# Residual add moved from the Vector engine to accumulating GpSimd DMAs, with a two-slot `part` buffer and per-slot `added` semaphores

A Trainium2 kernel in raw Bass, reviewed for correctness before it was run.

## The reference

~~~python
import numpy as np
import jax
import jax.numpy as jnp
def _softmax(x, axis=-1):
    return jax.nn.softmax(x, axis=axis)
def _gelu(x):
    return jax.nn.gelu(x, approximate=True)
def _silu(x):
    return jax.nn.silu(x)
def _sigmoid(x):
    return jax.nn.sigmoid(x)
def _layernorm(x, axis=-1, eps=1e-5):
    m = jnp.mean(x, axis=axis, keepdims=True)
    v = jnp.var(x, axis=axis, keepdims=True)
    return (x - m) / jnp.sqrt(v + eps)
def _scatter_add(tgt, idx, src, axis=0):
    return tgt.at[idx].add(src)
def _segment_sum(src, seg, n):
    return jax.ops.segment_sum(src, seg, n)
kernel_name = 'mk_conv_preact_d1_conv_nchw192_834165'
def setup_inputs(seed: int = 0):
    np.random.seed(seed)
    _w = jnp.asarray
    def _rec_inputs():
        import jax
        import jax.numpy as jnp
        _gk = jax.random.key(seed)
        x = -0.000357 + 1 * jax.random.normal(jax.random.fold_in(_gk, 1), (32, 192, 56, 56), jnp.float32)
        return x
    x = _rec_inputs()
    def _L0_conv_setup():
        import jax, jax.numpy as jnp
        import numpy as np
        B, CIN, H, W = (32, 192, 56, 56)
        COUT, K, PAD, STRIDE = (192, 3, 1, 1)
        key = jax.random.key(seed)
        k1, k2 = jax.random.split(key, 2)
        x = jax.random.normal(k1, (B, CIN, H, W), dtype=jnp.float32)
        weight = jax.random.normal(k2, (COUT, CIN * K * K), dtype=jnp.float32) * 0.02
        bias = jnp.zeros((COUT,), dtype=jnp.float32)
        return {'x': x, 'weight': weight, 'bias': bias}
    _L0_conv_all = _L0_conv_setup()
    _L0_conv_in = {k: v for k, v in _L0_conv_all.items() if k in ('weight', 'bias', )}
    del _L0_conv_all
    return {
        "x": x,
        "L0_conv_weight": _L0_conv_in["weight"],
        "L0_conv_bias": _L0_conv_in["bias"],
    }
def reference(x, L0_conv_weight, L0_conv_bias):
    import jax
    import jax.numpy as jnp
    def _L0_conv_ref(x, weight, bias):
        import jax, jax.numpy as jnp
        import numpy as np
        B, CIN, H, W = (32, 192, 56, 56)
        COUT, K, PAD, STRIDE = (192, 3, 1, 1)
        xp = jnp.pad(x, ((0, 0), (0, 0), (PAD, PAD), (PAD, PAD)))
        Bn, C, Hp, Wp = xp.shape
        Ho = (Hp - K) // STRIDE + 1
        Wo = (Wp - K) // STRIDE + 1
        patches = jnp.stack([xp[:, :, i:i + Ho * STRIDE:STRIDE, j:j + Wo * STRIDE:STRIDE] for i in range(K) for j in range(K)], axis=2)
        cols = patches.reshape(Bn, C * K * K, Ho * Wo)
        out = jnp.einsum('bkl,ok->bol', cols, weight) + bias[None, :, None]
        return out.reshape(Bn, COUT, Ho, Wo)
    def _gn(v, G=32, eps=1e-5):
        B_, C_, H_, W_ = v.shape
        g = v.reshape(B_, G, C_ // G, H_, W_)
        m = jnp.mean(g, axis=(2, 3, 4), keepdims=True)
        s = jnp.var(g, axis=(2, 3, 4), keepdims=True)
        return ((g - m) / jnp.sqrt(s + eps)).reshape(v.shape)
    def _ln_c(v, eps=1e-6):
        m = jnp.mean(v, axis=1, keepdims=True)
        s = jnp.var(v, axis=1, keepdims=True)
        return (v - m) / jnp.sqrt(s + eps)
    def _ln_t(v, eps=1e-5):
        m = jnp.mean(v, axis=-1, keepdims=True)
        s = jnp.var(v, axis=-1, keepdims=True)
        return (v - m) / jnp.sqrt(s + eps)
    def _to_tokens(v):
        B_, C_, H_, W_ = v.shape
        return v.reshape(B_, C_, H_ * W_).transpose(0, 2, 1)
    def _from_tokens(t, like):
        B_, C_, H_, W_ = like.shape
        return t.transpose(0, 2, 1).reshape(B_, C_, H_, W_)
    x = x + _L0_conv_ref(_gn(x), L0_conv_weight, L0_conv_bias)
    return x
_drawn_inputs = setup_inputs
def setup_inputs(seed=0):
    import zlib
    import numpy as np
    out = dict(_drawn_inputs(seed))
    spreads = {'L0_conv_bias': (0.0, 0.1)}
    factors = {}
    for name, (base, spread) in spreads.items():
        noise = np.random.default_rng([zlib.crc32(name.encode()), seed]).standard_normal(out[name].shape)
        drawn = base * np.exp(spread * noise) if base else spread * noise
        out[name] = jnp.asarray(drawn.astype(out[name].dtype))
    for name, factor in factors.items():
        out[name] = (out[name] * factor).astype(out[name].dtype)
    return out
~~~

## The kernel before

This version passed the check below.

~~~python
from contextlib import ExitStack
import numpy as np
import concourse.bass as bass
from concourse import mybir
F32 = mybir.dt.float32
F16 = mybir.dt.float16
BF16 = mybir.dt.bfloat16
I32 = mybir.dt.int32
ALU = mybir.AluOpType
ACT = mybir.ActivationFunctionType
AX = mybir.AxisListType
P = 128
IMAGES, CH, H, W = 32, 192, 56, 56
REST = CH - P
GROUPS, EPS = 32, 1e-5
PER_GROUP = CH // GROUPS
KX = 3
TAPS = 3 * KX
PAIRS = IMAGES // 2
OUT = 4
POINTS = OUT + 2
TILES = (4, 4, 3, 3)
STEPS = len(TILES)
FIRST_ROW = [OUT * sum(TILES[:j]) for j in range(STEPS)]
MAXT = max(TILES)
WP = W + 2
assert OUT * sum(TILES) == H
SLOT = {1: 0, 3: 1, 2: 2, 4: 3, 0: 4, 5: 5}
BANKS = POINTS // 2
A, B, R = 0, 1, 2
V_SCALE = 32.0
U_SCALE = 2.0 ** 14
LEAST = 2.0 ** -100
EXPONENT = 0x7F800000
PROLOGUE = [(R, 0), (A, 0), (B, 0), (R, 1)]
LEAD = len(PROLOGUE)
def group_matrices():
    a = np.arange(P) // PER_GROUP
    r = (P + np.arange(P) % REST) // PER_GROUP
    image = np.arange(P) // REST
    aa = a[:, None] == a[None]
    ra = r[:, None] == a[None]
    ar = a[:, None] == r[None]
    rr = (r[:, None] == r[None]) & (image[:, None] == image[None])
    mats = [aa, ra & (image[:, None] == 0), ra & (image[:, None] == 1),
            ar & (image[None] == 0), ar & (image[None] == 1), rr]
    return (np.stack(mats, axis=1) / PER_GROUP).astype(np.float32)
AA, RA0, RA1, AR0, AR1, RR = range(6)
def preact_conv(nc, x, w_rows, w_cols, bias, matrices, identity, out):
    with ExitStack() as ctx:
        def sb(name, shape, dt=F32):
            return ctx.enter_context(nc.sbuf_tensor(name, shape, dt))
        def sem(name):
            return ctx.enter_context(nc.semaphore(name))
        xt = sb("xt", [P, 2, 3, H, W])
        norm = sb("norm", [P, 2, OUT * MAXT + 2, W])
        diff = sb("diff", [P, MAXT, OUT, W])
        quad = sb("quad", [P, MAXT, 2, W])
        v = sb("v", [P, MAXT, POINTS, W])
        va = sb("va", [P, 2, 2, 2, MAXT, POINTS, WP], F16)
        vr = sb("vr", [P, 2, MAXT, POINTS, WP], F16)
        st = sb("st", [P, 2, 2, 2, MAXT, POINTS, WP], F16)
        m13 = sb("m13", [P, 2, 2 * MAXT * W])
        sums = sb("sums", [P, 2, 2 * MAXT * W])
        difs = sb("difs", [P, 2, 2 * MAXT * W])
        part = sb("part", [P, MAXT, OUT, W])
        ua = sb("ua", [P, 2, POINTS, KX, CH], F16)
        ur = sb("ur", [P, POINTS, KX, CH], F16)
        ul = sb("ul", [P, POINTS, CH], F16)
        us = sb("us", [P, POINTS, CH], F16)
        mats = sb("mats", [P, 6, P])
        ident = sb("ident", [P, P])
        ones = sb("ones", [P, P])
        biases = sb("biases", [P, 2])
        unscale = sb("unscale", [P, 2])
        minus = sb("minus", [P, 2])
        scales = sb("scales", [P, 6, 2])
        diag = sb("diag", [P, 2, P])
        row_scale = sb("row_scale", [P, CH])
        unread = sb("unread", [P, H * W], BF16)
        total = sb("total", [P, 3])
        neg_mean = sb("neg_mean", [P, 3])
        squares = sb("squares", [P, 3])
        ch_mean = sb("ch_mean", [P, 3])
        ch_var = sb("ch_var", [P, 3])
        mean = sb("mean", [P, 3])
        dev = sb("dev", [P, 3])
        spread = sb("spread", [P, 3])
        ve = sb("ve", [P, 3])
        sd = sb("sd", [P, 3])
        r0 = sb("r0", [P, 3])
        r1 = sb("r1", [P, 3])
        rstd = sb("rstd", [P, 2, 3])
        shift = sb("shift", [P, 2, 3])
        flat = xt[:, 1, :, :, :].rearrange("p u h w -> p (u h w)")
        WIDE = TAPS * CH
        wr = [flat[:, i * WIDE:(i + 1) * WIDE] for i in (0, 1)]
        wc = [flat[:, i * WIDE:(i + 1) * WIDE].rearrange("p (i k o) -> p i k o", i=3, k=KX)
              for i in (2, 3)]
        FU = POINTS * KX * CH
        assert FU == 2 * WIDE
        u = flat[:, 0:FU].rearrange("p (s k o) -> p s k o", s=POINTS, k=KX)
        low_rest = flat[:, 4 * WIDE:4 * WIDE + FU // 2].bitcast(F16)\
            .rearrange("p (s k o) -> p s k o", s=POINTS, k=KX)
        ps = ctx.enter_context(nc.psum_tensor("ps", [P, 8, 512], F32))
        STAT = 2 * BANKS
        x_loaded = [[sem(f"x_loaded{p}{t}") for t in range(3)] for p in range(2)]
        rows_loaded = sem("rows_loaded")
        cols_loaded = sem("cols_loaded")
        const_loaded = sem("const_loaded")
        cleared = sem("cleared")
        set_dve = sem("set_dve")
        diag_ready = sem("diag_ready")
        spread_out = sem("spread_out")
        weights_ready = sem("weights_ready")
        summed = sem("summed")
        moments_in = sem("moments_in")
        moments_out = sem("moments_out")
        var_ready = sem("var_ready")
        sd_ready = sem("sd_ready")
        stat_dve = sem("stat_dve")
        rstd_ready = sem("rstd_ready")
        sp_passed = sem("sp_passed")
        edged = sem("edged")
        normed = sem("normed")
        diffed = sem("diffed")
        v_ready = sem("v_ready")
        high_ready = sem("high_ready")
        low_ready = [sem(f"low_ready{t}") for t in range(3)]
        stacked = [sem("stacked0"), sem("stacked1")]
        products = sem("products")
        m13_ready = sem("m13_ready")
        halves = sem("halves")
        combined = sem("combined")
        residual = sem("residual")
        finished = sem("finished")
        y_stored = [sem("y_stored0"), sem("y_stored1")]
        STACK_INC = 8 * 16
        UNIT_INC = [16, 16, 32]
        PAIR_STORED = STEPS * sum(UNIT_INC)
        FREE = 2
        CREDIT = 16
        def outside(j):
            return (j == 0) + (j == STEPS - 1)
        def edges_before(j, t):
            order = [(R, 0), (A, 0), (B, 0), (R, 1), (A, 1), (B, 1), (R, 2), (A, 2), (B, 2), (R, 3), (A, 3), (B, 3)]
            return sum(outside(jj) for _, jj in order[:order.index((t, j)) + 1])
        block = ctx.enter_context(nc.Block())
        @block.sync
        def _(sp):
            def load(first, par):
                for t in (A, B):
                    sp.dma_start(xt[:, par, t], x[bass.ds(first + t, 1), 0:P].rearrange("n c h w -> (n c) h w"))\
                      .then_inc(x_loaded[par][t], 16)
                for i in (0, 1):
                    sp.dma_start(xt[i * REST:(i + 1) * REST, par, R],
                                 x[bass.ds(first + i, 1), P:CH].rearrange("n c h w -> (n c) h w"))\
                      .then_inc(x_loaded[par][R], 16)
            def store(first, par, t, j):
                rows = slice(FIRST_ROW[j], FIRST_ROW[j] + OUT * TILES[j])
                if t != R:
                    sp.dma_start(out[bass.ds(first + t, 1), 0:P, rows].rearrange("n c h w -> (n c) h w"),
                                 xt[:, par, t, rows]).then_inc(y_stored[par], 16)
                else:
                    for i in (0, 1):
                        sp.dma_start(out[bass.ds(first + i, 1), P:CH, rows].rearrange("n c h w -> (n c) h w"),
                                     xt[i * REST:(i + 1) * REST, par, t, rows]).then_inc(y_stored[par], 16)
            def stack(j, sp_):
                n = TILES[j] * POINTS * WP
                for i in (0, 1):
                    mine = slice(i * REST, (i + 1) * REST)
                    high = vr[mine, 0].rearrange("p t s c -> p (t s c)")
                    low = vr[mine, 1].rearrange("p t s c -> p (t s c)")
                    s1 = st[:, sp_, i, 0].rearrange("p t s c -> p (t s c)")
                    s2 = st[:, sp_, i, 1].rearrange("p t s c -> p (t s c)")
                    sp.dma_start(s1[0:REST, 0:n], high[:, 0:n]).then_inc(stacked[sp_], 16)
                    sp.dma_start(s1[REST:P, 0:n], low[:, 0:n]).then_inc(stacked[sp_], 16)
                    sp.dma_start(s2[0:REST, 0:n], high[:, 0:n]).then_inc(stacked[sp_], 16)
                    sp.dma_start(s2[REST:P, 0:n - 1], high[:, 1:n]).then_inc(stacked[sp_], 16)
            sp.dma_start(wr[0], w_rows[0:P]).then_inc(rows_loaded, 16)
            for i in (0, 1):
                sp.dma_start(wr[1][i * REST:(i + 1) * REST], w_rows[P:CH]).then_inc(rows_loaded, 16)
            sp.dma_start(mats[:], matrices).then_inc(const_loaded, 16)
            sp.dma_start(ident[:], identity).then_inc(const_loaded, 16)
            sp.dma_start(biases[:, 0:1], bias[0:P]).then_inc(const_loaded, 16)
            for i in (0, 1):
                sp.dma_start(biases[i * REST:(i + 1) * REST, 1:2], bias[P:CH]).then_inc(const_loaded, 16)
            load(0, 0)
            sp.dma_start(wc[0], w_cols[0:P]).then_inc(cols_loaded, 16)
            for i in (0, 1):
                sp.dma_start(wc[1][i * REST:(i + 1) * REST], w_cols[P:CH]).then_inc(cols_loaded, 16)
            for par in (0, 1):
                sp.sem_inc(y_stored[par], CREDIT)
            for k in (0, 1):
                sp.wait_ge(low_ready[R], k + 1)
                stack(k, k % 2)
            sp.wait_ge(weights_ready, 1)
            def body(m, last=False):
                for par in (0, 1):
                    final = last and par == 1
                    first = 4 * m + 2 * par
                    if not final:
                        sp.wait_ge(y_stored[1 - par], PAIR_STORED * (m + par) + CREDIT)
                        sp.sem_inc(sp_passed, 1)
                        load(first + 2, 1 - par)
                    for j in range(STEPS):
                        k = 8 * m + 4 * par + j
                        for t in (A, B, R):
                            sp.wait_ge(finished, 3 * k + t + 1 + FREE)
                            sp.sem_inc(sp_passed, 1)
                            store(first, par, t, j)
                        if not (final and j >= 2):
                            sp.wait_ge(low_ready[R], k + 3)
                            sp.sem_inc(sp_passed, 1)
                            sp.wait_ge(products, 3 * BANKS * (k + 1))
                            stack((j + 2) % STEPS, j % 2)
            with sp.Fori(0, PAIRS // 2 - 1) as m:
                body(m)
            body(PAIRS // 2 - 1, last=True)
            for par in (0, 1):
                sp.wait_ge(y_stored[par], PAIR_STORED * PAIRS // 2 + CREDIT)
        @block.tensor
        def _(pe):
            def average(rnd):
                src = (ch_mean, spread)[rnd]
                terms = [(A, [(AA, A), (RA0, R)]), (B, [(AA, B), (RA1, R)]), (R, [(AR0, A), (AR1, B), (RR, R)])]
                for t, parts in terms:
                    for i, (mat, s) in enumerate(parts):
                        mm = nc.tensor.matmul(ps[:, STAT + rnd, t:t + 1], mats[:, mat], src[:, s:s + 1],
                                              start=(i == 0), stop=(i == len(parts) - 1))
                mm.then_inc(moments_out, 1)
            def bank_of_products(b, g_par, t, j):
                n, kp = TILES[j], j % 2
                images = (t,) if t != R else (0, 1)
                couts = slice(0, P) if t != R else slice(P, CH)
                for s in (2 * b, 2 * b + 1):
                    at_cols = slice((s % 2) * n * W, (s % 2 + 1) * n * W)
                    def parts(i, part, kx):
                        return va[:, kp, i, part, 0:n, s, kx:kx + W]
                    def stacks(i, which, kx):
                        return st[:, kp, i, which, 0:n, s, kx:kx + W]
                    terms = []
                    for kx in range(KX):
                        terms += [(ua[:, 0, s, kx, couts], parts, 0, kx),
                                  (ua[:, 1, s, kx, couts], parts, 0, kx),
                                  (ua[:, 0, s, kx, couts], parts, 1, kx)]
                    terms += [(ur[:, s, kx, couts], stacks, 0, kx) for kx in range(KX)]
                    terms += [(ul[:, s, couts], stacks, 0, KX - 1), (us[:, s, couts], stacks, 1, 0)]
                    for i_term, (lhs, tile_of, which, kx) in enumerate(terms):
                        for i in images:
                            at = slice(0, P) if t != R else slice(i * REST, (i + 1) * REST)
                            mm = nc.tensor.matmul(ps[at, BANKS * g_par + b, at_cols], lhs, tile_of(i, which, kx),
                                                  start=(i_term == 0), stop=(i_term == len(terms) - 1))
                mm.then_inc(products, 1)
            pe.wait_ge(const_loaded, 80)
            pe.wait_ge(cleared, 1)
            pe.wait_ge(diag_ready, 1)
            nc.tensor.matmul(ps[:, 0, 0:P], ones[:], diag[:, 0], start=True, stop=True)
            nc.tensor.matmul(ps[:, 1, 0:REST], ones[0:REST], diag[0:REST, 1, 0:REST], start=True, stop=True)\
              .then_inc(spread_out, 1)
            for rnd in (0, 1):
                pe.wait_ge(moments_in, rnd + 1)
                average(rnd)
            pe.wait_ge(weights_ready, 1)
            def body(n, last=False):
                for j in range(STEPS):
                    k = STEPS * n + j
                    for t in (A, B, R):
                        g_par = (j + t) % 2
                        if t != R:
                            pe.wait_ge(low_ready[t], k + 1)
                        if t == A:
                            pe.wait_ge(stacked[j % 2], STACK_INC * (2 * n + j // 2 + 1))
                        for b in range(BANKS):
                            rnd = {(2, B, 0): 0, (2, R, 0): 1}.get((j, t, b))
                            if rnd is not None and not last:
                                pe.wait_ge(moments_in, 2 * n + 3 + rnd)
                                average(rnd)
                            pe.wait_ge((m13_ready, halves, finished)[b], 3 * k + t + 1)
                            bank_of_products(b, g_par, t, j)
            with pe.Fori(0, PAIRS - 1) as n:
                body(n)
            body(PAIRS - 1, last=True)
        @block.scalar
        def _(act):
            SUM_STEPS = 7
            def x_flat(par, t):
                return xt[:, par, t].rearrange("p h w -> p (h w)")
            def sum_x(p, par, t, m):
                act.wait_ge(x_loaded[par][t], UNIT_INC[t] * (m + 1))
                if not (isinstance(p, int) and p == 0 and t == A):
                    act.wait_ge(summed, SUM_STEPS * p + t)
                nc.scalar.activation(unread[:], x_flat(par, t), ACT.Copy, accum_out=total[:, t:t + 1])\
                  .then_inc(summed, 1)
            def negate_means(p):
                act.wait_ge(summed, SUM_STEPS * p + 3)
                nc.scalar.mul(neg_mean[:], total[:], -1.0 / (H * W)).then_inc(summed, 1)
            def sum_squares(p, par, t):
                act.wait_ge(summed, SUM_STEPS * p + 4 + t)
                nc.scalar.activation(unread[:], x_flat(par, t), ACT.Square, bias=neg_mean[:, t:t + 1],
                                     accum_out=squares[:, t:t + 1]).then_inc(summed, 1)
            def deviation(p):
                act.wait_ge(var_ready, p + 1)
                nc.scalar.activation(sd[:], ve[:], ACT.Sqrt).then_inc(sd_ready, 1)
            def normalise(q_par, t, par, j):
                first, n = FIRST_ROW[j] - 1, OUT * TILES[j] + 2
                top, bottom = max(first, 0), min(first + n, H)
                nc.scalar.activation(norm[:, q_par, top - first:bottom - first], xt[:, par, t, top:bottom],
                                     ACT.Identity, bias=shift[:, par, t:t + 1], scale=rstd[:, par, t:t + 1])\
                  .then_inc(normed, 1)
            def high(q, t, j):
                n = TILES[j]
                act.wait_ge(v_ready, q + 1)
                to = va[:, j % 2, t, 0, 0:n] if t != R else vr[:, 0, 0:n]
                nc.scalar.copy(to[:, :, :, 1:1 + W].rearrange("p t s c -> p (t s) c"),
                               v[:, 0:n].rearrange("p t s c -> p (t s) c")).then_inc(high_ready, 1)
            for t in (A, B, R):
                sum_x(0, 0, t, 0)
            negate_means(0)
            for t in (A, B, R):
                sum_squares(0, 0, t)
            deviation(0)
            act.wait_ge(cleared, 3)
            act.wait_ge(const_loaded, 80)
            act.wait_ge(rstd_ready, 1)
            normalise(0, R, 0, 0)
            following = PROLOGUE[1:] + [(A, 1)]
            for q, (t, k) in enumerate(PROLOGUE):
                if q:
                    act.wait_ge(v_ready, q)
                nt, nk = following[q]
                normalise((q + 1) % 2, nt, 0, nk)
                if (t, k) == (R, 1):
                    act.wait_ge(stacked[0], STACK_INC)
                high(q, t, k)
            def m1_m3(k, j, t):
                n, g_par, c = TILES[j] * W, (j + t) % 2, t // 2
                act.wait_ge(products, BANKS * (3 * k + t) + 1)
                act.wait_ge(halves, 3 * k + t + 1)
                bank = ps[:, BANKS * g_par]
                nc.scalar.activation(m13[:, g_par, 0:n], bank[:, 0:n], ACT.Identity,
                                     bias=biases[:, c:c + 1], scale=unscale[:, c:c + 1])
                nc.scalar.mul(m13[:, g_par, n:2 * n], bank[:, n:2 * n], unscale[:, c:c + 1])\
                  .then_inc(m13_ready, 1)
            act.wait_ge(weights_ready, 1)
            m1_m3(0, 0, A)
            def body(m, last=False):
                for par in (0, 1):
                    final = last and par == 1
                    p, p_par = 2 * m + par + 1, 1 - par
                    for j in range(STEPS):
                        k = 8 * m + 4 * par + j
                        for t in (A, B, R):
                            if (j, t) == (2, B) and not final:
                                deviation(p)
                            ahead = {A: 1, B: 1, R: 2}[t]
                            if not (final and j + ahead >= STEPS):
                                if t == R:
                                    act.wait_ge(stacked[(j + 1) % 2],
                                                STACK_INC * (4 * m + 2 * par + (j + 1) // 2 + 1))
                                high(LEAD + 3 * k + t, t, (j + ahead) % STEPS)
                            if t != R:
                                m1_m3(k, j, t + 1)
                            elif not (final and j == STEPS - 1):
                                m1_m3(k + 1, (j + 1) % STEPS, A)
                            nt, nj = (t + 1) % 3, j + {A: 1, B: 2, R: 2}[t]
                            if (j, t) == (2, B) and not final:
                                act.wait_ge(rstd_ready, p + 1)
                            if not (final and nj >= STEPS):
                                normalise((LEAD + j + t + 1) % 2, nt, (par + nj // STEPS) % 2, nj % STEPS)
                            if final:
                                continue
                            if (j, t) == (0, B):
                                sum_x(p, p_par, A, m + par)
                            if (j, t) == (0, R):
                                sum_x(p, p_par, B, m + par)
                                sum_x(p, p_par, R, m + par)
                            if (j, t) == (1, A):
                                negate_means(p)
                                sum_squares(p, p_par, A)
                            if (j, t) == (1, B):
                                sum_squares(p, p_par, B)
                                sum_squares(p, p_par, R)
            with act.Fori(0, PAIRS // 2 - 1) as m:
                body(m)
            body(PAIRS // 2 - 1, last=True)
        @block.vector
        def _(dve):
            setup_steps = [0]
            def link(ins):
                setup_steps[0] += 1
                ins.then_inc(set_dve, 1)
                dve.wait_ge(set_dve, setup_steps[0])
            CHAIN = 13
            def link_stat(ins, p, i):
                ins.then_inc(stat_dve, 1)
                dve.wait_ge(stat_dve, CHAIN * p + i)
            def channel_moments(p):
                dve.wait_ge(summed, 7 * p + 7)
                link_stat(nc.vector.tensor_scalar(ch_mean[:], neg_mean[:], -1.0, None, ALU.mult), p, 1)
                link_stat(nc.vector.tensor_scalar(ch_var[:], squares[:], 1.0 / (H * W), None, ALU.mult), p, 2)
                dve.sem_inc(moments_in, 1)
            def group_mean(p):
                dve.wait_ge(moments_out, 2 * p + 1)
                link_stat(nc.vector.tensor_copy(mean[:], ps[:, STAT, 0:3]), p, 3)
                link_stat(nc.vector.tensor_tensor(dev[:], ch_mean[:], mean[:], ALU.subtract), p, 4)
                link_stat(nc.vector.tensor_tensor(dev[:], dev[:], dev[:], ALU.mult), p, 5)
                link_stat(nc.vector.tensor_tensor(spread[:], dev[:], ch_var[:], ALU.add), p, 6)
                dve.sem_inc(moments_in, 1)
            def group_var(p):
                dve.wait_ge(moments_out, 2 * p + 2)
                link_stat(nc.vector.tensor_scalar(ve[:], ps[:, STAT + 1, 0:3], EPS, None, ALU.add), p, 7)
                dve.sem_inc(var_ready, 1)
            def group_rstd(p, par):
                dve.wait_ge(sd_ready, p + 1)
                link_stat(nc.vector.reciprocal(r0[:], sd[:]), p, 8)
                link_stat(nc.vector.tensor_tensor(r1[:], ve[:], r0[:], ALU.mult), p, 9)
                link_stat(nc.vector.scalar_tensor_tensor(r1[:], r1[:], -0.5, r0[:], ALU.mult, ALU.mult), p, 10)
                link_stat(nc.vector.tensor_scalar(r1[:], r1[:], V_SCALE, 1.5 * V_SCALE, ALU.mult, ALU.add), p, 11)
                link_stat(nc.vector.tensor_tensor(rstd[:, par], r0[:], r1[:], ALU.mult), p, 12)
                link_stat(nc.vector.scalar_tensor_tensor(shift[:, par], mean[:], -1.0, rstd[:, par],
                                                         ALU.mult, ALU.mult), p, 13)
                dve.sem_inc(rstd_ready, 1)
            def set_edges(q_par, j):
                if j == 0:
                    nc.vector.memset(norm[:, q_par, 0], 0.0).then_inc(edged, 1)
                if j == STEPS - 1:
                    nc.vector.memset(norm[:, q_par, OUT * TILES[j] + 1], 0.0).then_inc(edged, 1)
            def differences(q, q_par, j, p, t):
                n = TILES[j]
                dve.wait_ge(normed, q + 1)
                if outside(j):
                    dve.wait_ge(edged, 6 * p + edges_before(j, t))
                g = norm[:, q_par]
                nc.vector.tensor_tensor(diff[:, 0:n].rearrange("p t i c -> p (t i c)"),
                                        g[:, 2:OUT * n + 2].rearrange("p h c -> p (h c)"),
                                        g[:, 0:OUT * n].rearrange("p h c -> p (h c)"), ALU.subtract)
                d12 = g[:, 1:1 + OUT * n].rearrange("p (t i) c -> p t (i c)", i=OUT)[:, :, 0:2 * W]
                d34 = g[:, 1:1 + OUT * n].rearrange("p (t i) c -> p t (i c)", i=OUT)[:, :, 2 * W:4 * W]
                nc.vector.scalar_tensor_tensor(quad[:, 0:n].rearrange("p t i c -> p t (i c)"), d12, -4.0, d34,
                                               ALU.mult, ALU.add).then_inc(diffed, 1)
            def transform(q, j):
                n = TILES[j]
                dve.wait_ge(diffed, q + 1)
                d01 = diff[:, 0:n, 0:2].rearrange("p t i c -> p t (i c)")
                d23 = diff[:, 0:n, 2:4].rearrange("p t i c -> p t (i c)")
                nc.vector.scalar_tensor_tensor(v[:, 0:n, 4:6].rearrange("p t i c -> p t (i c)"), d01, -4.0, d23,
                                               ALU.mult, ALU.add)
                for i, f in ((3, 2.0), (4, -2.0)):
                    nc.vector.scalar_tensor_tensor(v[:, 0:n, SLOT[i]], diff[:, 0:n, 1], f, diff[:, 0:n, 2],
                                                   ALU.mult, ALU.add)
                nc.vector.tensor_tensor(v[:, 0:n, SLOT[1]], quad[:, 0:n, 1], quad[:, 0:n, 0], ALU.add)
                nc.vector.tensor_tensor(v[:, 0:n, SLOT[2]], quad[:, 0:n, 1], quad[:, 0:n, 0], ALU.subtract)\
                  .then_inc(v_ready, 1)
            def low(q, t, j):
                n = TILES[j]
                dve.wait_ge(high_ready, q + 1)
                src = va[:, j % 2, t] if t != R else vr
                view = lambda part_: src[:, part_, 0:n, :, 1:1 + W].rearrange("p t s c -> p (t s) c")
                nc.vector.tensor_tensor(view(1), v[:, 0:n].rearrange("p t s c -> p (t s) c"), view(0),
                                        ALU.subtract).then_inc(low_ready[t], 1)
            def form_halves(k, t, g_par, j):
                n, c = 2 * TILES[j] * W, t // 2
                dve.wait_ge(m13_ready, 3 * k + t + 1 + FREE)
                dve.wait_ge(products, 3 * BANKS * k + BANKS * t + 2)
                m24 = ps[:, BANKS * g_par + 1, 0:n]
                nc.vector.scalar_tensor_tensor(sums[:, g_par, 0:n], m24, unscale[:, c:c + 1], m13[:, g_par, 0:n],
                                               ALU.mult, ALU.add)
                nc.vector.scalar_tensor_tensor(difs[:, g_par, 0:n], m24, minus[:, c:c + 1], m13[:, g_par, 0:n],
                                               ALU.mult, ALU.add).then_inc(halves, 1)
            def combine(k, t, g_par, j, rows):
                n = TILES[j]
                if rows[0] == 0:
                    dve.wait_ge(halves, 3 * k + t + 1 + FREE)
                for row in rows:
                    src, f = (sums, difs)[row % 2], 2.0 ** row
                    one, two = (src[:, g_par, i * n * W:(i + 1) * n * W].rearrange("p (t c) -> p t c", c=W)
                                for i in (0, 1))
                    ins = nc.vector.scalar_tensor_tensor(part[:, 0:n, row], two, f, one, ALU.mult, ALU.add)
                if rows[-1] == OUT - 1:
                    ins.then_inc(combined, 1)
            def add_x(k, t, par, j):
                n = TILES[j]
                dve.wait_ge(combined, 3 * k + t + 1)
                y = xt[:, par, t, FIRST_ROW[j]:FIRST_ROW[j] + OUT * n].rearrange("p h c -> p (h c)")
                nc.vector.tensor_tensor(y, part[:, 0:n].rearrange("p t i c -> p (t i c)"), y, ALU.add)\
                  .then_inc(residual, 1)
            def finish(k, t, g_par, par, j):
                n, c = TILES[j], t // 2
                dve.wait_ge(residual, 3 * k + t + 1)
                dve.wait_ge(products, 3 * BANKS * k + BANKS * t + 3)
                y = xt[:, par, t, FIRST_ROW[j]:FIRST_ROW[j] + OUT * n].rearrange("p (t i) c -> p t i c", i=OUT)
                for i, row in ((0, 0), (1, 3)):
                    m = ps[:, BANKS * g_par + 2, i * n * W:(i + 1) * n * W].rearrange("p (t c) -> p t c", c=W)
                    ins = nc.vector.scalar_tensor_tensor(y[:, :, row], m, unscale[:, c:c + 1], y[:, :, row],
                                                         ALU.mult, ALU.add)
                ins.then_inc(finished, 1)
            nc.vector.memset(ones[:], 1.0).then_inc(cleared, 1)
            for tile_ in (va[:].rearrange("p a b c t s w -> p (a b c t s) w"),
                          vr[:].rearrange("p c t s w -> p (c t s) w")):
                nc.vector.memset(tile_[:, :, 0:WP:WP - 1], 0.0).then_inc(cleared, 1)
            for banks_free in (m13_ready, halves, finished):
                dve.sem_inc(banks_free, FREE)
            dve.wait_ge(rows_loaded, 48)
            for c in (0, 1):
                nc.vector.tensor_reduce(scales[:, 0, c:c + 1], wr[c], AX.X, ALU.max).then_inc(set_dve, 1)
                nc.vector.tensor_reduce(scales[:, 1, c:c + 1], wr[c], AX.X, ALU.min).then_inc(set_dve, 1)
            setup_steps[0] = 4
            dve.wait_ge(set_dve, 4)
            link(nc.vector.scalar_tensor_tensor(scales[:, 2], scales[:, 1], -1.0, scales[:, 0],
                                                ALU.mult, ALU.max))
            link(nc.vector.tensor_scalar(scales[:, 3], scales[:, 2], LEAST, None, ALU.max))
            link(nc.vector.tensor_scalar(scales[:, 4].bitcast(I32), scales[:, 3].bitcast(I32), EXPONENT, None,
                                         ALU.bitwise_and))
            link(nc.vector.tensor_scalar(unscale[:], scales[:, 4], 1.0 / (U_SCALE * V_SCALE), None, ALU.mult))
            link(nc.vector.tensor_scalar(minus[:], unscale[:], -1.0, None, ALU.mult))
            link(nc.vector.reciprocal(scales[:, 5], unscale[:]))
            dve.wait_ge(const_loaded, 80)
            for c in (0, 1):
                link(nc.vector.tensor_scalar(diag[:, c], ident[:], scales[:, 5, c:c + 1], 1.0 / V_SCALE,
                                             ALU.mult, ALU.mult))
            dve.sem_inc(diag_ready, 1)
            dve.wait_ge(spread_out, 1)
            link(nc.vector.tensor_copy(row_scale[:, 0:P], ps[:, 0, 0:P]))
            link(nc.vector.tensor_copy(row_scale[:, P:CH], ps[:, 1, 0:REST]))
            dve.wait_ge(cols_loaded, 48)
            def weights(c):
                g = wc[c]
                for i in range(3):
                    for kx in range(KX):
                        ins = nc.vector.tensor_tensor(g[:, i, kx], g[:, i, kx], row_scale[:], ALU.mult)
                link(ins)
                g0, g1, g2 = (g[:, i].rearrange("p k o -> p (k o)") for i in range(3))
                to = {i: u[:, SLOT[i]].rearrange("p k o -> p (k o)") for i in range(POINTS)}
                nc.vector.tensor_scalar(to[0], g0, 0.25, None, ALU.mult)
                nc.vector.tensor_copy(to[5], g2)
                nc.vector.tensor_tensor(to[1], g0, g2, ALU.add)
                link(nc.vector.scalar_tensor_tensor(to[3], g2, 4.0, g0, ALU.mult, ALU.add))
                nc.vector.tensor_tensor(to[2], to[1], g1, ALU.subtract)
                link(nc.vector.scalar_tensor_tensor(to[4], g1, -2.0, to[3], ALU.mult, ALU.add))
                nc.vector.tensor_tensor(to[1], to[1], g1, ALU.add)
                link(nc.vector.scalar_tensor_tensor(to[3], g1, 2.0, to[3], ALU.mult, ALU.add))
                for i, f in ((1, -1.0 / 6), (2, -1.0 / 6), (3, 1.0 / 24), (4, 1.0 / 24)):
                    ins = nc.vector.tensor_scalar(to[i], to[i], f, None, ALU.mult)
                link(ins)
                high_, low_ = (ua[:, 0], ua[:, 1]) if c == 0 else (ur[:], low_rest)
                link(nc.vector.tensor_copy(high_, u))
                link(nc.vector.tensor_tensor(low_, u, high_, ALU.subtract))
            weights(0)
            channel_moments(0)
            group_mean(0)
            group_var(0)
            group_rstd(0, 0)
            for q_, (_, k) in enumerate(PROLOGUE[:2]):
                set_edges(q_, k)
            for q, (t, k) in enumerate(PROLOGUE):
                differences(q, q % 2, k, 0, t)
                if q == 1:
                    set_edges(0, PROLOGUE[2][1])
                transform(q, k)
                low(q, t, k)
                if q == 0:
                    weights(1)
                    for i in (0, 1):
                        mine = slice(i * REST, (i + 1) * REST)
                        link(nc.vector.tensor_copy(us[mine], low_rest[mine, :, i]))
                    link(nc.vector.tensor_copy(ul[:], low_rest[:, :, KX - 1]))
                    dve.sem_inc(weights_ready, 1)
            def body(m, last=False):
                for par in (0, 1):
                    final = last and par == 1
                    p, p_par = 2 * m + par + 1, 1 - par
                    for j in range(STEPS):
                        k = 8 * m + 4 * par + j
                        for t in (A, B, R):
                            g_par = (j + t) % 2
                            q, q_par = LEAD + 3 * k + t, (LEAD + j + t) % 2
                            ahead = {A: 1, B: 1, R: 2}[t]
                            jj = (j + ahead) % STEPS
                            of = 2 * m + par + (j + ahead) // STEPS
                            prepares = not (final and j + ahead >= STEPS)
                            form_halves(k, t, g_par, j)
                            if prepares:
                                differences(q, q_par, jj, of, t)
                            nj = j + {A: 1, B: 2, R: 2}[t]
                            if not (final and nj >= STEPS):
                                set_edges(1 - q_par, nj % STEPS)
                            if not final and (j, t) == (2, B):
                                group_var(p)
                            combine(k, t, g_par, j, (0, 1))
                            if prepares:
                                transform(q, jj)
                            combine(k, t, g_par, j, (2, 3))
                            if not final and (j, t) == (1, R):
                                channel_moments(p)
                            add_x(k, t, par, j)
                            if not final and (j, t) == (2, B):
                                group_rstd(p, p_par)
                            if prepares:
                                low(q, t, jj)
                            finish(k, t, g_par, par, j)
                            if not final and (j, t) == (2, A):
                                group_mean(p)
            with dve.Fori(0, PAIRS // 2 - 1) as m:
                body(m)
            body(PAIRS // 2 - 1, last=True)
def kernel(x, L0_conv_weight, L0_conv_bias):
    import concourse.bacc as bacc
    from concourse.bass_utils import run_bass_kernel_spmd
    weight = np.ascontiguousarray(L0_conv_weight)
    arrays = {
        "x": np.ascontiguousarray(x),
        "w_rows": weight,
        "w_cols": np.ascontiguousarray(weight.reshape(CH, CH, 3, KX).transpose(1, 2, 3, 0)),
        "bias": np.ascontiguousarray(L0_conv_bias).reshape(CH, 1),
        "matrices": group_matrices(),
        "identity": np.eye(P, dtype=np.float32),
    }
    nc = bacc.Bacc("TRN2", target_bir_lowering=False, num_devices=1)
    args = [nc.dram_tensor(name, a.shape, F32, kind="ExternalInput").ap() for name, a in arrays.items()]
    out = nc.dram_tensor("out", (IMAGES, CH, H, W), F32, kind="ExternalOutput").ap()
    preact_conv(nc, *args, out)
    r = run_bass_kernel_spmd(nc, [arrays], core_ids=[0])
    return r.results[0]["out"]
~~~

## The change

The Vector engine no longer adds the input to each output tile. It finishes the convolution result in `part`, and a GpSimd-issued DMA with `accum_op=ALU.add` adds that result onto the input tile in `xt`. `part` gets two slots that alternate by unit, so that one slot can drain while the next is filled. The `added` semaphores, one per slot, tell the Sync engine when a tile may be stored and the Vector engine when a slot may be rewritten.

~~~diff
--- before.py
+++ after.py
@@ -62,9 +62,9 @@
         st = sb("st", [P, 2, 2, 2, MAXT, POINTS, WP], F16)
         m13 = sb("m13", [P, 2, 2 * MAXT * W])
         sums = sb("sums", [P, 2, 2 * MAXT * W])
         difs = sb("difs", [P, 2, 2 * MAXT * W])
-        part = sb("part", [P, MAXT, OUT, W])
+        part = sb("part", [P, 2, MAXT, OUT, W])
         ua = sb("ua", [P, 2, POINTS, KX, CH], F16)
         ur = sb("ur", [P, POINTS, KX, CH], F16)
         ul = sb("ul", [P, POINTS, CH], F16)
         us = sb("us", [P, POINTS, CH], F16)
@@ -131,10 +131,11 @@
         products = sem("products")
         m13_ready = sem("m13_ready")
         halves = sem("halves")
         combined = sem("combined")
-        residual = sem("residual")
         finished = sem("finished")
+        added = [sem("added0"), sem("added1")]
+        pool_passed = sem("pool_passed")
         y_stored = [sem("y_stored0"), sem("y_stored1")]
         STACK_INC = 8 * 16
         UNIT_INC = [16, 16, 32]
         PAIR_STORED = STEPS * sum(UNIT_INC)
@@ -144,8 +145,10 @@
             return (j == 0) + (j == STEPS - 1)
         def edges_before(j, t):
             order = [(R, 0), (A, 0), (B, 0), (R, 1), (A, 1), (B, 1), (R, 2), (A, 2), (B, 2), (R, 3), (A, 3), (B, 3)]
             return sum(outside(jj) for _, jj in order[:order.index((t, j)) + 1])
+        def adds(m, par, j, t):
+            return 3 * STEPS * m + 3 * STEPS // 2 * par + (3 * j + t) // 2
         block = ctx.enter_context(nc.Block())
         @block.sync
         def _(sp):
             def load(first, par):
@@ -205,9 +208,9 @@
                         load(first + 2, 1 - par)
                     for j in range(STEPS):
                         k = 8 * m + 4 * par + j
                         for t in (A, B, R):
-                            sp.wait_ge(finished, 3 * k + t + 1 + FREE)
+                            sp.wait_ge(added[(j + t) % 2], 16 * (adds(m, par, j, t) + 1))
                             sp.sem_inc(sp_passed, 1)
                             store(first, par, t, j)
                         if not (final and j >= 2):
                             sp.wait_ge(low_ready[R], k + 3)
@@ -383,8 +386,23 @@
                                 sum_squares(p, p_par, R)
             with act.Fori(0, PAIRS // 2 - 1) as m:
                 body(m)
             body(PAIRS // 2 - 1, last=True)
+        @block.gpsimd
+        def _(pool):
+            def body(m):
+                for par in (0, 1):
+                    for j in range(STEPS):
+                        n, rows = TILES[j], slice(FIRST_ROW[j], FIRST_ROW[j] + OUT * TILES[j])
+                        for t in (A, B, R):
+                            k = 8 * m + 4 * par + j
+                            pool.wait_ge(finished, 3 * k + t + 1 + FREE)
+                            pool.sem_inc(pool_passed, 1)
+                            pool.dma_start(xt[:, par, t, rows].rearrange("p h c -> p (h c)"),
+                                           part[:, (j + t) % 2, 0:n].rearrange("p t i c -> p (t i c)"),
+                                           accum_op=ALU.add).then_inc(added[(j + t) % 2], 16)
+            with pool.Fori(0, PAIRS // 2) as m:
+                body(m)
         @block.vector
         def _(dve):
             setup_steps = [0]
             def link(ins):
@@ -475,26 +493,19 @@
                 for row in rows:
                     src, f = (sums, difs)[row % 2], 2.0 ** row
                     one, two = (src[:, g_par, i * n * W:(i + 1) * n * W].rearrange("p (t c) -> p t c", c=W)
                                 for i in (0, 1))
-                    ins = nc.vector.scalar_tensor_tensor(part[:, 0:n, row], two, f, one, ALU.mult, ALU.add)
+                    ins = nc.vector.scalar_tensor_tensor(part[:, g_par, 0:n, row], two, f, one, ALU.mult, ALU.add)
                 if rows[-1] == OUT - 1:
                     ins.then_inc(combined, 1)
-            def add_x(k, t, par, j):
-                n = TILES[j]
+            def finish(k, t, g_par, j):
+                n, c = TILES[j], t // 2
                 dve.wait_ge(combined, 3 * k + t + 1)
-                y = xt[:, par, t, FIRST_ROW[j]:FIRST_ROW[j] + OUT * n].rearrange("p h c -> p (h c)")
-                nc.vector.tensor_tensor(y, part[:, 0:n].rearrange("p t i c -> p (t i c)"), y, ALU.add)\
-                  .then_inc(residual, 1)
-            def finish(k, t, g_par, par, j):
-                n, c = TILES[j], t // 2
-                dve.wait_ge(residual, 3 * k + t + 1)
                 dve.wait_ge(products, 3 * BANKS * k + BANKS * t + 3)
-                y = xt[:, par, t, FIRST_ROW[j]:FIRST_ROW[j] + OUT * n].rearrange("p (t i) c -> p t i c", i=OUT)
                 for i, row in ((0, 0), (1, 3)):
                     m = ps[:, BANKS * g_par + 2, i * n * W:(i + 1) * n * W].rearrange("p (t c) -> p t c", c=W)
-                    ins = nc.vector.scalar_tensor_tensor(y[:, :, row], m, unscale[:, c:c + 1], y[:, :, row],
-                                                         ALU.mult, ALU.add)
+                    y = part[:, g_par, 0:n, row]
+                    ins = nc.vector.scalar_tensor_tensor(y, m, unscale[:, c:c + 1], y, ALU.mult, ALU.add)
                 ins.then_inc(finished, 1)
             nc.vector.memset(ones[:], 1.0).then_inc(cleared, 1)
             for tile_ in (va[:].rearrange("p a b c t s w -> p (a b c t s) w"),
                           vr[:].rearrange("p c t s w -> p (c t s) w")):
@@ -586,20 +597,22 @@
                             if not (final and nj >= STEPS):
                                 set_edges(1 - q_par, nj % STEPS)
                             if not final and (j, t) == (2, B):
                                 group_var(p)
+                            before = adds(m, par, j, t)
+                            if not (par == 0 and 3 * j + t < 2):
+                                dve.wait_ge(added[g_par], 16 * before)
                             combine(k, t, g_par, j, (0, 1))
                             if prepares:
                                 transform(q, jj)
                             combine(k, t, g_par, j, (2, 3))
                             if not final and (j, t) == (1, R):
                                 channel_moments(p)
-                            add_x(k, t, par, j)
                             if not final and (j, t) == (2, B):
                                 group_rstd(p, p_par)
                             if prepares:
                                 low(q, t, jj)
-                            finish(k, t, g_par, par, j)
+                            finish(k, t, g_par, j)
                             if not final and (j, t) == (2, A):
                                 group_mean(p)
             with dve.Fori(0, PAIRS // 2 - 1) as m:
                 body(m)
~~~

## The check

The check is the build for the chip, then a run in the instruction-level simulator with its race detector on. The run must end, and the outputs must be finite and agree with the reference within bounds. The ways it can end:

A. it passes
B. a data race: two accesses to the same memory (SBUF, PSUM or DRAM) that nothing orders, a PSUM bank conflict among them
C. a semaphore race: a wait that different increments can meet, or an increment or clear that is not ordered with a wait and can change what the wait sees
D. deadlock or hang: instructions wait on each other for ever, whether the build finds the cycle, the simulator stops, or the run times out
E. NaN or inf turns up in an output or on the way
F. wrong values: finite, but they differ from the reference by more than the check allows
G. a read of memory that was never written or still holds another tile's data, or an access out of bounds
H. the build refuses the kernel: no space, an operand or instruction that the hardware rules do not allow, or a check of the builder such as low-precision accumulation
I. the chip stops the program with an error

## The review, before the run

Number the units of a pair u = 3j+t, from 0 to 11. The slot is `(j + t) % 2`, which equals u % 2. A pair has 12 units, so slots keep alternating across pairs and across trips.

**Counts.** `adds` gives 12m + 6·par + u//2, the number of earlier DMAs on that slot. Each DMA adds 16, and the store waits for `16 * (adds + 1)`, which is its own DMA. Pool's `Fori(0, PAIRS // 2)` covers all 8 trips. Its wait on `finished` at `3 * k + t + 1 + FREE` includes the credit of 2. These counts agree.

**`xt`.**
- `normalise` of tile j+1 reads the last row of tile j. `differences` for that tile waits on `normed` and precedes `finish` of tile j on the Vector engine. Pool waits on `finished`, so the accumulate comes after the read.
- Stores wait on `added`, and loads wait on `y_stored`. No reload can overtake an accumulate.
- Neighbouring accumulates touch disjoint rows.

**`part` inside a unit.** `finish` waits on `combined` before it reads rows 0 and 3. The last write increments `finished`, and Pool waits for that before it issues the DMA. This is safe.

**`part` across units.** This place deserves the least trust. `combine` of unit u overwrites the slot that unit u-2's DMA reads. The guard is `dve.wait_ge(added[g_par], 16 * before)`, under `if not (par == 0 and 3 * j + t < 2)`.

That test is evaluated in Python while the loop body is built, and it does not look at m. It is right for m = 0, where the slots are fresh and the wait would be for 0. It also drops the wait for units 0 and 1 of every later trip and of the final `body`, where `before` is 12m.

Take m = 1:
- Unit 0 writes `part[:, 0]`, last read by the DMA of unit 10 of the previous pair (j=3, B). The needed wait is `added[0]` ≥ 192.
- The Vector engine's latest wait on `added[0]` was at unit 10 itself, for 16·11 = 176, which covers only unit 8.
- Unit 1 and `part[:, 1]` have the same gap against unit 11.

Indirect orderings:
- Nothing waits on `sp_passed` or `pool_passed`.
- The Sync engine issues the stack for step k+2 after the `added` waits of step k. The products of step k therefore follow the adds of step k-2, but units 10 and 11 belong to step k-1.
- The stack for step k+1 does follow those adds, but the Scalar engine first waits for it at (k, R), after both unguarded combines.
- The load at the top of the trip waits for all the old stores. It reaches the Scalar engine through `sum_x` at (0, B), too late for unit 0, and unit 1's `combine` does not wait on `summed`.
- `m13_ready`, `products` and `normed` at unit 0 carry none of this.
- Each engine has its own `Fori`, with no barrier between engines in the code.

So the DMA's read of `part` and the `combine` write are unordered. By time the DMA probably ends during unit 11, so values would likely be right, but a race detector should report it. A semaphore hazard follows: unit 0's DMA can increment `added[0]` while unit 10's is still unordered with it. The `combine` write comes earlier.

**Other checks.**
- The Trainium skill (DMA: Bandwidth & Descriptors) allows accumulating DMAs only from GpSimd, which is used. Both sides are fp32 with equal `[P, 4·n·56]` shapes.
- SBUF comes to about 199,900 bytes per partition, under the roughly 208 KiB that remain usable.
- No wait cycle: Pool needs only `finished` of u-2, which precedes the Vector engine's wait at u.
- PSUM bank use and its credits are unchanged.
- Numerics: only the order of the fp32 additions changes.

A 7, B 77, C 7, D 2, E 1, F 2, G 1, H 3, I 0

Forecast: B

## The result

The version failed with a data race.

~~~text
RaceCondition: Single-core race (core 0)
WRITE(part) without proper synchronization with prior op READ(part) that updates added0 to 192, but this WRITE only waited on added0 >= 176. The prior op is SDMA packets on SWDGE queue 0 (qPoolDynamic) engines 0,1,2,3,4,5,6,7,8,9,10,11,12,13,14,15 (#22 on engine 0).
Prior Instruction I-4468 :  PL DMACopy out=[dt.float32@xt_set+15008:[[18816, 128], [1, 672]]] in=[dt.float32@part_set:[[1792, 128], [1, 672]]] queue=qPoolDynamic mode=Copy oob_is_err=True cce_op=AluOpType.add single_packet=False ant_dge_precooked=False  update:S[added0]+=16
Current Instruction I-4690 : DVE TensorScalarPtr wait:S[halves]>=R[DVE_tmp_4674] out=[dt.float32@part_set:[[1792, 128], [224, 4], [1, 56]]] in=[dt.float32@sums_set+224:[[896, 128], [1, 224]], 1, dt.float32@sums_set:[[896, 128], [1, 224]]] op0=AluOpType.mult reverse0=False op1=AluOpType.add reverse1=False apply_transpose=False is_tensor_scalar_addr=False is_scalar_tensor_tensor=True is_tensor_tensor_scan=False negate_second_output=False 
~~~

## The repair

A later version passed the same check. Against the failing version:

~~~diff
--- before.py
+++ after.py
@@ -133,7 +133,8 @@
         halves = sem("halves")
         combined = sem("combined")
         finished = sem("finished")
-        added = [sem("added0"), sem("added1")]
+        added = sem("added")
+        in_place = sem("in_place")
         pool_passed = sem("pool_passed")
         y_stored = [sem("y_stored0"), sem("y_stored1")]
         STACK_INC = 8 * 16
@@ -146,8 +147,6 @@
         def edges_before(j, t):
             order = [(R, 0), (A, 0), (B, 0), (R, 1), (A, 1), (B, 1), (R, 2), (A, 2), (B, 2), (R, 3), (A, 3), (B, 3)]
             return sum(outside(jj) for _, jj in order[:order.index((t, j)) + 1])
-        def adds(m, par, j, t):
-            return 3 * STEPS * m + 3 * STEPS // 2 * par + (3 * j + t) // 2
         block = ctx.enter_context(nc.Block())
         @block.sync
         def _(sp):
@@ -209,7 +208,7 @@
                     for j in range(STEPS):
                         k = 8 * m + 4 * par + j
                         for t in (A, B, R):
-                            sp.wait_ge(added[(j + t) % 2], 16 * (adds(m, par, j, t) + 1))
+                            sp.wait_ge(in_place, 3 * k + t + 1 + FREE)
                             sp.sem_inc(sp_passed, 1)
                             store(first, par, t, j)
                         if not (final and j >= 2):
@@ -399,7 +398,9 @@
                             pool.sem_inc(pool_passed, 1)
                             pool.dma_start(xt[:, par, t, rows].rearrange("p h c -> p (h c)"),
                                            part[:, (j + t) % 2, 0:n].rearrange("p t i c -> p (t i c)"),
-                                           accum_op=ALU.add).then_inc(added[(j + t) % 2], 16)
+                                           accum_op=ALU.add).then_inc(added, 16)
+                            pool.wait_ge(added, 16 * (3 * k + t + 1))
+                            pool.sem_inc(in_place, 1)
             with pool.Fori(0, PAIRS // 2) as m:
                 body(m)
         @block.vector
@@ -510,8 +511,8 @@
             for tile_ in (va[:].rearrange("p a b c t s w -> p (a b c t s) w"),
                           vr[:].rearrange("p c t s w -> p (c t s) w")):
                 nc.vector.memset(tile_[:, :, 0:WP:WP - 1], 0.0).then_inc(cleared, 1)
-            for banks_free in (m13_ready, halves, finished):
-                dve.sem_inc(banks_free, FREE)
+            for free in (m13_ready, halves, finished, in_place):
+                dve.sem_inc(free, FREE)
             dve.wait_ge(rows_loaded, 48)
             for c in (0, 1):
                 nc.vector.tensor_reduce(scales[:, 0, c:c + 1], wr[c], AX.X, ALU.max).then_inc(set_dve, 1)
@@ -598,9 +599,7 @@
                                 set_edges(1 - q_par, nj % STEPS)
                             if not final and (j, t) == (2, B):
                                 group_var(p)
-                            before = adds(m, par, j, t)
-                            if not (par == 0 and 3 * j + t < 2):
-                                dve.wait_ge(added[g_par], 16 * before)
+                            dve.wait_ge(in_place, 3 * k + t + 1)
                             combine(k, t, g_par, j, (0, 1))
                             if prepares:
                                 transform(q, jj)
~~~

## Which parts matter

Each of these was run through the same check:

- the repair without its part at lines 149 to 150 (from `def adds(m, par, j, t):`) of the failing version: passed the check
- the repair without its part at lines 513 to 514 (from `for banks_free in (m13_ready, halves, finished):`) of the failing version: deadlocked ("DeadlockException: Deadlock detected! / simulate(): machine quiescent with 41 timeline(s) still parked — deadlock: /   core 0 I-1036: parked on DeviceAcquire { device: Engine { engine: PE, component: WAIT_STAGE }, role: OTHER, parts: DeviceParts { mask: 65535, mode: 0 } }")

## Why

**The fault.** In the Vector engine's `body`, these lines guard the reuse of a `part` slot:

`if not (par == 0 and 3 * j + t < 2):`
`dve.wait_ge(added[g_par], 16 * before)`

The `if` runs in Python when the body is built, and it does not look at `m`. It leaves the wait out for units 0 and 1 of the pair with `par == 0`, in every trip of the `Fori` and in the final `body`. Only trip 0 has fresh slots there. In every later trip the slots were last read by the accumulating DMAs of units 10 and 11 of the previous pair.

**Matching the message.** The prior DMA writes `xt_set+15008`.
- One parity of `xt` is 3·56·56 = 9408 elements, so the parity is 1 and 5600 remain.
- One tensor is 3136, so t is B and 2464 = 44·56 remain. Row 44 is `FIRST_ROW[3]`.
- The length 672 = 12·56 fits `TILES[3]` = 3.

This is unit 3·3+1 = 10, on slot 0. The value 192 fixes the trip. `adds` gives 12m + 6 + 5 earlier DMAs, and 16·(12m + 12) = 192 gives m = 0.

The racing write starts at offset 0 of `part_set` and covers 4 rows of 56 with a step of 224. That is slot 0, row 0, of a tile with n = 4. Unit 0 of trip 1 fits: it is the next unit to write slot 0. Its missing wait would have been for 16·12 = 192. The Vector engine's latest wait on `added[0]` was at unit 10 itself, for 16·11 = 176. These are the message's two numbers.

**The repair.** The line that closes the race is `dve.wait_ge(in_place, 3 * k + t + 1)`, which runs on every unit. Let U = 3k+t. `in_place` starts at 2 through `FREE`, so reaching U+1 means that U−1 accumulates have landed. Units 0 to U−2 are then done, and U−2 is the last reader of the slot.

The count is true only because Pool runs `pool.wait_ge(added, 16 * (3 * k + t + 1))` before `pool.sem_inc(in_place, 1)`. The increment therefore follows the landing of the DMA, not its issue. This is a real ordering and does not merely silence the checker.

The Sync engine's wait moved to `in_place`, since the per-slot `added` semaphores are gone. Its own condition is unchanged: the unit's add has landed.

**Parts run.** Leaving `adds` in place passed, so deleting it is tidying.

Leaving out the credit deadlocked, and the code shows a cycle that accounts for it.
- On unit 0 the Vector engine runs `form_halves`, then waits for `in_place` ≥ 1. `combine` and `finish` come after that wait.
- Pool first waits for `finished` ≥ 3, which holds only the credit of 2. Its `in_place` increment comes after that wait.
- The third increment of `finished` is in the Vector engine's `finish`, so each waits for the other.

The printed line names a parked PE instruction, one of 41 parked timelines. Which wait in the code it is was not traced.

**Not settled.** A smaller repair might keep the per-slot semaphores and wait unconditionally for `16 * before` (not run). Whether the Pool wait after each DMA could be dropped under such a scheme is also not run. Unit 1 has the same gap against unit 11 by the code, but the tool printed only one race.

## On a chip

It could do harm: nothing orders the `combine` write after the DMA's read of the same slot, so the DMA could add rows of a later tile onto `xt` and give wrong values with no error. The missing order rests on the code, and the Trainium skill ("DMA: Bandwidth & Descriptors") makes the full completion count the sign that a DMA is done. Whether the timing on a chip would let the write overtake the read is not shown.

## The review in hindsight

The forecast was right, and the review named both the line and the numbers. The deciding step was reading the guard as Python: "That test is evaluated in Python while the loop body is built, and it does not look at m." Counting at m = 1 then gave a needed 192 against the last wait of 176, which the tool printed.

The second useful step was to go through the indirect orderings (stacks, loads, `sum_x`) and find that each either covers only earlier adds or comes too late for the unguarded `combine` of unit 0.

One remark had no support: "By time the DMA probably ends during unit 11, so values would likely be right". Nothing printed gives the duration of these DMAs, and no comparison of values was printed.

## What to carry to other kernels

When a wait is skipped for the first uses of a buffer, check whether the test sees the loop variable. A Python `if` that skips a wait inside a body that a hardware loop repeats drops that wait on every trip. Compute the needed semaphore value for the first unit of trip 1, and compare it with the last value that the engine really waited for. An initial credit lets the same wait stand on every trip, but where the count includes the credit, the credit must be there: without it the repair deadlocked.
